# Node bias moved from an accumulating matmul to a per-node vector update; accumulator clearing and index loads re-spread over engines and semaphores

A Trainium2 kernel in raw Bass, reviewed for correctness before it was run.

## The reference

~~~python
import numpy as np
import jax
import jax.numpy as jnp
def _softmax(x, axis=-1):
    return jax.nn.softmax(x, axis=axis)
def _gelu(x):
    return jax.nn.gelu(x, approximate=True)
def _silu(x):
    return jax.nn.silu(x)
def _sigmoid(x):
    return jax.nn.sigmoid(x)
def _layernorm(x, axis=-1, eps=1e-05):
    m = jnp.mean(x, axis=axis, keepdims=True)
    v = jnp.var(x, axis=axis, keepdims=True)
    return (x - m) / jnp.sqrt(v + eps)
def _scatter_add(tgt, idx, src, axis=0):
    return tgt.at[idx].add(src)
def _segment_sum(src, seg, n):
    return jax.ops.segment_sum(src, seg, n)
kernel_name = 'mk_gnn_preln_d2_gnn_r8_4cfd62'
def setup_inputs(seed: int=0):
    np.random.seed(seed)
    _w = jnp.asarray
    def _rec_inputs():
        import jax
        import jax.numpy as jnp
        _gk = jax.random.key(seed)
        x = -0.0003713 + 1 * jax.random.normal(jax.random.fold_in(_gk, 1), (6250, 128), jnp.float32)
        src = jax.random.randint(jax.random.fold_in(_gk, 2), (200000,), 0, 6250, jnp.int32)
        dst = jnp.minimum((6250 * jax.random.uniform(jax.random.fold_in(_gk, 3), (200000,)) ** 2.0).astype(jnp.int32), 49999)
        _o = jnp.argsort(dst, stable=True)
        src = src[_o]
        dst = dst[_o]
        edge_attr_64 = 0.000102155 + 1.00015 * jax.random.normal(jax.random.fold_in(_gk, 11), (200000, 64), jnp.float32)
        edge_weight = jax.random.uniform(jax.random.fold_in(_gk, 13), (200000,), jnp.float32, 0.0, 0.999999)
        return (x, src, dst, edge_attr_64, edge_weight)
    x, src, dst, edge_attr_64, edge_weight = _rec_inputs()
    def _L0_gnn_setup():
        import jax, jax.numpy as jnp
        import numpy as np
        N_NODES = 12500
        N_EDGES = 62500
        IN_CH = 128
        EDGE_CH = 64
        def _glorot(key, shape):
            fan_in, fan_out = (shape[0], shape[1])
            lim = (6.0 / (fan_in + fan_out)) ** 0.5
            return jax.random.uniform(key, shape, jnp.float32, -lim, lim)
        key = jax.random.key(seed)
        ks = jax.random.split(key, 14)
        x = jax.random.normal(ks[0], (N_NODES, IN_CH), jnp.float32)
        edge_index = jax.random.randint(ks[1], (2, N_EDGES), 0, N_NODES, jnp.int64)
        edge_attr = jax.random.normal(ks[2], (N_EDGES, EDGE_CH), jnp.float32)
        timestamps = jax.random.uniform(ks[3], (N_EDGES,), jnp.float32)
        We1 = _glorot(ks[4], (EDGE_CH, 2 * EDGE_CH))
        be1 = jnp.zeros((2 * EDGE_CH,), jnp.float32)
        We2 = _glorot(ks[5], (2 * EDGE_CH, IN_CH))
        be2 = jnp.zeros((IN_CH,), jnp.float32)
        Wt = _glorot(ks[6], (1, IN_CH))
        bt = jnp.zeros((IN_CH,), jnp.float32)
        Wn1 = _glorot(ks[7], (2 * IN_CH, IN_CH))
        bn1 = jnp.zeros((IN_CH,), jnp.float32)
        Wn2 = _glorot(ks[8], (IN_CH, IN_CH))
        bn2 = jnp.zeros((IN_CH,), jnp.float32)
        return {'x': x, 'edge_index': edge_index, 'edge_attr': edge_attr, 'timestamps': timestamps, 'We1': We1, 'be1': be1, 'We2': We2, 'be2': be2, 'Wt': Wt, 'bt': bt, 'Wn1': Wn1, 'bn1': bn1, 'Wn2': Wn2, 'bn2': bn2}
    _L0_gnn_all = _L0_gnn_setup()
    _L0_gnn_in = {k: v for k, v in _L0_gnn_all.items() if k in ('We1', 'be1', 'We2', 'be2', 'Wt', 'bt', 'Wn1', 'bn1', 'Wn2', 'bn2')}
    del _L0_gnn_all
    def _L1_gnn_setup():
        import jax, jax.numpy as jnp
        import numpy as np
        N_NODES = 6250
        key = jax.random.key(seed)
        ks = jax.random.split(key, 5)
        d_in, d_out = (128, 128)
        x = jax.random.normal(ks[0], (N_NODES, d_in), dtype=jnp.float32)
        edge_index = jax.random.randint(ks[1], (2, 100000), 0, N_NODES, dtype=jnp.int64)
        W1 = jax.random.normal(ks[2], (d_in, d_out), dtype=jnp.float32) * (1.0 / np.sqrt(d_in))
        b1 = jnp.zeros((d_out,), dtype=jnp.float32)
        W2 = jax.random.normal(ks[3], (d_out, d_out), dtype=jnp.float32) * (1.0 / np.sqrt(d_out))
        b2 = jnp.zeros((d_out,), dtype=jnp.float32)
        return {'x': x, 'edge_index': edge_index, 'W1': W1, 'b1': b1, 'W2': W2, 'b2': b2}
    _L1_gnn_all = _L1_gnn_setup()
    _L1_gnn_in = {k: v for k, v in _L1_gnn_all.items() if k in ('W1', 'b1', 'W2', 'b2')}
    del _L1_gnn_all
    return {'x': x, 'src': src, 'dst': dst, 'edge_attr_64': edge_attr_64, 'edge_weight': edge_weight, 'L0_gnn_We1': _L0_gnn_in['We1'], 'L0_gnn_be1': _L0_gnn_in['be1'], 'L0_gnn_We2': _L0_gnn_in['We2'], 'L0_gnn_be2': _L0_gnn_in['be2'], 'L0_gnn_Wt': _L0_gnn_in['Wt'], 'L0_gnn_bt': _L0_gnn_in['bt'], 'L0_gnn_Wn1': _L0_gnn_in['Wn1'], 'L0_gnn_bn1': _L0_gnn_in['bn1'], 'L0_gnn_Wn2': _L0_gnn_in['Wn2'], 'L0_gnn_bn2': _L0_gnn_in['bn2'], 'L1_gnn_W1': _L1_gnn_in['W1'], 'L1_gnn_b1': _L1_gnn_in['b1'], 'L1_gnn_W2': _L1_gnn_in['W2'], 'L1_gnn_b2': _L1_gnn_in['b2']}
def reference(x, src, dst, edge_attr_64, edge_weight, L0_gnn_We1, L0_gnn_be1, L0_gnn_We2, L0_gnn_be2, L0_gnn_Wt, L0_gnn_bt, L0_gnn_Wn1, L0_gnn_bn1, L0_gnn_Wn2, L0_gnn_bn2, L1_gnn_W1, L1_gnn_b1, L1_gnn_W2, L1_gnn_b2):
    import jax
    import jax.numpy as jnp
    def _L0_gnn_ref(x, edge_index, edge_attr, timestamps, We1, be1, We2, be2, Wt, bt, Wn1, bn1, Wn2, bn2):
        import jax, jax.numpy as jnp
        import numpy as np
        N_NODES = 12500
        N_EDGES = 62500
        IN_CH = 128
        EDGE_CH = 64
        def _glorot(key, shape):
            fan_in, fan_out = (shape[0], shape[1])
            lim = (6.0 / (fan_in + fan_out)) ** 0.5
            return jax.random.uniform(key, shape, jnp.float32, -lim, lim)
        ts = timestamps[:, None]
        ef = jax.nn.relu(edge_attr @ We1 + be1) @ We2 + be2
        tw = jax.nn.sigmoid(ts @ Wt + bt)
        ef = ef * tw
        row, col = (edge_index[0], edge_index[1])
        combined = jnp.concatenate([x[row], ef], axis=1)
        msg = jax.nn.relu(combined @ Wn1 + bn1) @ Wn2 + bn2
        out = jax.ops.segment_sum(msg, col, num_segments=x.shape[0])
        return out + x
    def _L1_gnn_ref(x, edge_index, W1, b1, W2, b2):
        import jax, jax.numpy as jnp
        import numpy as np
        N_NODES = 6250
        src, dst = (edge_index[0], edge_index[1])
        agg = jax.ops.segment_sum(x[src], dst, num_segments=x.shape[0])
        h = x + agg
        h = jax.nn.relu(h @ W1 + b1)
        h = h @ W2 + b2
        return jax.nn.relu(h)
    edge_index = jnp.stack([src, dst])
    h = jnp.maximum(_layernorm(x, axis=-1), 0.0)
    x = x + _L0_gnn_ref(h, edge_index, edge_attr_64, edge_weight, L0_gnn_We1, L0_gnn_be1, L0_gnn_We2, L0_gnn_be2, L0_gnn_Wt, L0_gnn_bt, L0_gnn_Wn1, L0_gnn_bn1, L0_gnn_Wn2, L0_gnn_bn2)
    h = jnp.maximum(_layernorm(x, axis=-1), 0.0)
    x = x + _L1_gnn_ref(h, edge_index, L1_gnn_W1, L1_gnn_b1, L1_gnn_W2, L1_gnn_b2)
    return x
_drawn_inputs = setup_inputs
def setup_inputs(seed=0):
    import zlib
    import numpy as np
    out = dict(_drawn_inputs(seed))
    spreads = {'L0_gnn_be1': (0.0, 0.1),
     'L0_gnn_be2': (0.0, 0.1),
     'L0_gnn_bt': (0.0, 0.65),
     'L0_gnn_bn1': (0.0, 0.1),
     'L0_gnn_bn2': (0.0, 0.1),
     'L1_gnn_b1': (0.0, 2.0),
     'L1_gnn_b2': (0.0, 2.0)}
    factors = {'edge_weight': 45.774, 'L0_gnn_Wt': 7.198}
    for name, (base, spread) in spreads.items():
        noise = np.random.default_rng([zlib.crc32(name.encode()), seed]).standard_normal(out[name].shape)
        drawn = base * np.exp(spread * noise) if base else spread * noise
        out[name] = jnp.asarray(drawn.astype(out[name].dtype))
    for name, factor in factors.items():
        out[name] = (out[name] * factor).astype(out[name].dtype)
    return out
~~~

## The kernel before

This version passed the check below.

Parts that the change does not touch are left out, as marked.

~~~python
from contextlib import ExitStack
import concourse.bass as bass
from concourse import mybir
F32 = mybir.dt.float32
F32R = mybir.dt.float32r
BF16 = mybir.dt.bfloat16
F16 = mybir.dt.float16
I32 = mybir.dt.int32
ALU = mybir.AluOpType
ACT = mybir.ActivationFunctionType
AX = mybir.AxisListType
P = 128
D = 128
K_EDGE = 64
N_NODES = 6250
N_EDGES = 200000
EPS = 1e-5
NT = -(-N_NODES // P)
GT = 7
NG = NT // GT
N_PAD = NT * P
assert NG * GT == NT
TB = 4
BLK = TB * P
RING = 4
NPAIR = -(-N_EDGES // (2 * BLK * RING)) * RING
NBODY = NPAIR // RING
NB = 2 * NPAIR
NTILE = NB * TB
E_PAD = NTILE * P
W_LOG2 = 6
W = 1 << W_LOG2
ACC = N_PAD + W
NBP = 98
NBJ = NB // NBP
assert NBP * NBJ == NB
MAX_SWEEPS = N_PAD // W + 1
FULL_TILES = N_EDGES // P
TAIL = N_EDGES % P
assert TAIL in (0, 32, 64, 96)
CW = 10
CK = CW * NT
VT = 6
VH = VT // 2
CB = 5
NCB = 26
NWIN = CB * NCB
NH = NWIN // 2
C_NODES = NWIN * CW
assert CB > RING and NCB % 2 == 0 and CK <= 512 and NWIN % 2 == 0 and NH <= P and NCB < NBODY
ROUND = 1.5 * 2.0 ** 23
VISIT = 2048
MAX_VISITS = -(-NTILE // VT)
assert NTILE <= VISIT and VISIT * (MAX_VISITS + 1) < 2 ** 24
NP3 = 3
ZK = NP3 * NP3
def gnn_program(nc, x, ea, ew, src, src_tiles, dst_tiles, dst_blocks, We1, be1, We2, be2, Wt, bt, Wn1, bn1, Wn2, bn2,
                W1, b1, W2, b2, out):
    ctx = ExitStack()
    with ctx:
        def sb(name, shape, dt=F32):
            return ctx.enter_context(nc.sbuf_tensor(name, shape, dt))
        def sem(name):
            return ctx.enter_context(nc.semaphore(name))
        def dram(name, shape, dt=F32):
            return nc.dram_tensor(name, shape, dt, kind="Internal").ap()
        table0 = dram("table0", (N_PAD, D))
        table1 = dram("table1", (N_PAD, NP3 * D), BF16)
        ew_rows = dram("ew_rows", (ZK, E_PAD), BF16)
        base_d = dram("base_d", (NB,), I32)
# ... lines 71 to 73 left out
        win_d = dram("win_d", (NWIN,), I32)
        xs = sb("xs", [P, NT, D])
        nodes = sb("nodes", [P, NT, D])
        acc = sb("acc", [P, 2, ACC])
        stats = sb("stats", [P, NT, 6])
        mean = sb("mean", [P, NT])
        half = sb("half", [P, NT])
        var = sb("var", [P, NT])
        rstd = sb("rstd", [P, NT])
        shift = sb("shift", [P, NT])
        we1 = sb("we1", [P, D])
        we2 = sb("we2", [P, D])
        wn1a = sb("wn1a", [P, D])
        wn1b = sb("wn1b", [P, D])
        wn2 = sb("wn2", [P, D])
        w1 = sb("w1", [P, D])
        w2 = sb("w2", [P, D])
        cols = sb("cols", [P, 4])
        be1_c, be2_c, bt_c, b1_c = (cols[:, i:i + 1] for i in range(4))
        bn1_r = sb("bn1_r", [P, D])
        bn2_r = sb("bn2_r", [P, D])
        b2_r = sb("b2_r", [P, D])
        wt_f = sb("wt_f", [ZK, D])
# ... lines 97 to 100 left out
        EC = E_PAD // P
        CROW = CB * CW
        HOT = VT * (P + CK) // 2
        sizes = [EC, NP3 * EC // 2, RING * BLK, RING * BLK, 2 * BLK]
        arena = sb("arena", [P, max(sum(sizes), 2 * (NTILE + VT) + 2 * NT * CROW + HOT)])
        cuts = [sum(sizes[:i]) for i in range(len(sizes) + 1)]
        ew_f, ew_p, ea_s, ew_s, hid = (arena[:, a:b] for a, b in zip(cuts, cuts[1:]))
# ... lines 108 to 115 left out
        src_i = rel_add.bitcast(I32)
        c_sums = [arena[:, at + j * NT * CROW:at + (j + 1) * NT * CROW].rearrange("p (a n) -> p a n", a=NT) for j in (0, 1)]
        at += 2 * NT * CROW
        hot_src = arena[:, at:at + VT * P // 2].bitcast(BF16).rearrange("p (t c) -> p t c", t=VT)
        at += VT * P // 2
        hot_key = arena[:, at:at + VT * CK // 2].bitcast(BF16).rearrange("p (t c) -> p t c", t=VT)
        c_rows = sb("c_rows", [CROW, D])
        dst_t = sb("dst_t", [P, NTILE], I32)
        least = sb("least", [NBP, NBJ], I32)
        great = sb("great", [NBP, NBJ], I32)
# ... lines 126 to 141 left out
        idx = sb("idx", [P, RING, 2 * TB], I32)
        RROW = RING * 2 * TB * D
        big = sb("big", [P, RROW * NP3 // 2])
        assert RROW * NP3 // 2 == RROW + 2 * TB * D + 2 * BLK
        rows = big[:, 0:RROW].rearrange("p (u q t d) -> p u q t d", u=RING, q=2, t=TB)
        msg_flat = big[:, RROW:RROW + 2 * TB * D]
        msg = msg_flat.rearrange("p (q t d) -> p q t d", q=2, t=TB)
        tw = big[:, RROW + 2 * TB * D:RROW + 2 * TB * D + 2 * BLK].rearrange("p (q c) -> p q c", q=2)
        rows1 = big[:, :].bitcast(BF16).rearrange("p (u q t i d) -> p u q t i d", u=RING, q=2, t=TB, i=NP3)
        counts = [big[0:1, s * GT * D:(s + 1) * GT * D].rearrange("p (t d) -> p t d", t=GT) for s in (0, 1)]
        parts = big[:, 0:2 * GT * D * NP3 // 2].bitcast(BF16).rearrange("p (s t i d) -> p s t i d", s=2, t=GT, i=NP3)
        left = big[:, GT * D * NP3:GT * D * NP3 + GT * D].rearrange("p (t d) -> p t d", t=GT)
        ef = sb("ef", [P, 2, BLK])
        half_at = RROW + 2 * TB * D - GT * D
        stages, stages2 = ([a[:, 0:GT * D].rearrange("p (t d) -> p t d", t=GT) for a in pair] for pair in (
            (big[:, RROW + 2 * TB * D:], big[:, half_at:]),
            (ef[:, :, :].rearrange("p q c -> p (q c)"), big[:, half_at - GT * D:])))
        assert NBJ * BLK + 2 * NB <= half_at - GT * D and GT * D * (NP3 + 1) <= RROW + 2 * TB * D
        dst_b = big[0:NBP, 0:NBJ * BLK].bitcast(I32).rearrange("p (j c) -> p j c", j=NBJ)
        cand_row, span_row = big[0:1, NBJ * BLK:NBJ * BLK + NB], big[0:1, NBJ * BLK + NB:NBJ * BLK + 2 * NB].bitcast(I32)
        acc_flat = acc[:, :, :].rearrange("p s n -> p (s n)")
        tleast_all, tgreat_all = (acc_flat[:, i * NTILE:(i + 1) * NTILE].bitcast(I32) for i in (0, 1))
        meets, firsts = (acc_flat[:, i * NTILE:(i + 1) * NTILE] for i in (2, 3))
        tile_up = ew_f
        assert 4 * NTILE <= 2 * ACC and NTILE == EC
        hot = sb("hot", [P, 2, TB, W], F32R)
        hot1 = sb("hot1", [P, 2, TB, W], BF16)
        BANK = 512
        ps = ctx.enter_context(nc.psum_tensor("ps", [P, 8 * BANK], F32))
# ... lines 171 to 176 left out
        p_c = [ps[:, q * BANK:q * BANK + CK] for q in (0, 1)]
        p_cs = ps[0:CROW, 2 * BANK:2 * BANK + D]
        p_cst = ps[:, 3 * BANK:3 * BANK + CROW]
        p_turn, p_prod = ([ps[:, q * BANK:q * BANK + GT * D].rearrange("p (t d) -> p t d", t=GT) for q in pair]
                          for pair in ((0, 4), (2, 6)))
        ident = sb("ident", [P, P])
        x_loaded = [sem(f"x_loaded{g}") for g in range(NG)]
        params_loaded = sem("params_loaded")
        dst_loaded = sem("dst_loaded")
        ew_loaded = sem("ew_loaded")
        consts_made = sem("consts_made")
        base_made = sem("base_made")
        base_stored = sem("base_stored")
        base_loaded = sem("base_loaded")
        sweeps_made = sem("sweeps_made")
        ew_split = sem("ew_split")
        ew_stored = sem("ew_stored")
        wt_placed = sem("wt_placed")
        pool_chain = sem("pool_chain")
# ... lines 196 to 221 left out
        msg_made = sem("msg_made")
        acc_added = sem("acc_added")
        hot_made = sem("hot_made")
        rel_made = sem("rel_made")
        rel1_made = sem("rel1_made")
        windows_moved = sem("windows_moved")
        x1_stats = sem("x1_stats")
        out_chain = sem("out_chain")
        acc_staged = sem("acc_staged")
        upd_mm = sem("upd_mm")
        x1_made = sem("x1_made")
        normed1 = sem("normed1")
        staged1 = sem("staged1")
        turned1 = sem("turned1")
        acc1_made = sem("acc1_made")
        idx1_loaded = [sem(f"idx1_loaded{u}") for u in range(RING)]
        gathered1 = [[sem(f"gathered1{u}{q}") for q in (0, 1)] for u in range(RING)]
        slot1_free = sem("slot1_free")
        hot1_made = sem("hot1_made")
# ... lines 241 to 264 left out
        N_PARAMS = 16
# ... lines 266 to 272 left out
            return nc.s_assert_within(start + b, 0, NBODY - 1,
                                      skip_runtime_bounds_check_because="b ends at NBODY - start")
        def group(ap, g):
            return ap[:, bass.ds(g * GT, GT)]
        def acc_group(g, which=0):
            v = acc[:, which, 0:N_PAD].rearrange("f (p t) -> f t p", t=NT)
            return v[:, bass.ds(g * GT, GT), :]
        @block.sync
        def _(sp):
            for g in range(NG):
                sp.dma_start(xs[:, g * GT:(g + 1) * GT, :],
                             x[:, g * GT * D:(g + 1) * GT * D].rearrange("p (t d) -> p t d", d=D))\
                  .then_inc(x_loaded[g], 16)
                if g == 0:
                    sp.dma_start(dst_b, dst_blocks).then_inc(dst_loaded, 16)
                    sp.dma_start(ew_f, ew).then_inc(ew_loaded, 16)
                    sp.dma_start(dst_t[:, :], dst_tiles).then_inc(dst_loaded, 16)
            for to, of in ((wn1a, Wn1[0:D, :]), (wn1b, Wn1[D:2 * D, :]), (we2, We2), (wn2, Wn2), (w1, W1), (w2, W2)):
                sp.dma_start(to[:, :], of).then_inc(params_loaded, 16)
            for q in (0, 1):
                sp.dma_start(we1[q * K_EDGE:(q + 1) * K_EDGE, :], We1).then_inc(params_loaded, 16)
            with nc.allow_non_contiguous_dma(reason="four bias columns"):
                for i, b in enumerate((be1, be2, bt, b1)):
                    sp.dma_start(cols[:, i:i + 1], b.rearrange("(p a) -> p a", a=1)).then_inc(params_loaded, 16)
            for to, b in ((bn1_r, bn1), (bn2_r, bn2), (b2_r, b2)):
                sp.dma_start(to[:, :], b.rearrange("(a d) -> a d", a=1).to_broadcast([P, D])).then_inc(params_loaded, 16)
            sp.dma_start(wt_f[:, :], Wt.to_broadcast([ZK, D])).then_inc(params_loaded, 16)
# ... lines 300 to 322 left out
            sweeps, start, total, bodies = load_params(sp)
            t0 = table0.rearrange("(p t) d -> p t d", t=NT)
            with sp.Fori(0, NG) as g:
                sp.wait_ge(nodes_made, g + 1)
# ... lines 327 to 338 left out
                        sp.dma_start(ew_s[:, u, :, :], ew_v[:, bass.ds(pair, 1), :, :].rearrange("k a q c -> k (a q) c"))\
                          .then_inc(in_loaded[u], 16)
            sp.wait_ge(win_made, 2)
            for h in (0, 1):
                sp.dma_start(win_d[h * NH:(h + 1) * NH].rearrange("(p a) -> p a", a=1), win_i[0:NH, h:h + 1])\
                  .then_inc(win_stored, 16)
            sp.wait_ge(win_stored, 32)
            sp.dma_start(win_row[:, :], win_d.rearrange("(a n) -> a n", a=1)).then_inc(win_loaded, 16)
            sp.wait_ge(acc_added, sweeps * NB)
            sp.dma_start(src_i, src_tiles).then_inc(src_loaded, 16)
            t1 = table1.rearrange("(p t) d -> p t d", t=NT)
            for g in range(NG):
                sp.wait_ge(parts_made, g + 1)
                sp.dma_start(t1[:, g * GT:(g + 1) * GT, :], parts[:, g % 2].rearrange("p t i d -> p t (i d)"))\
                  .then_inc(table1_stored[g % 2], 16)
            body = sp.alloc_register("body")
            sp.reg_mov(body, 0)
            with sp.Fori(0, sweeps) as s:
                with sp.Fori(0, bodies) as b:
# ... lines 358 to 365 left out
            with sp.Fori(0, NG) as g:
                sp.wait_ge(out_made, g + 1)
                sp.dma_start(ov[:, bass.ds(g * GT, GT), :], xs[:, bass.ds(g * GT, GT), :]).then_inc(out_stored, 16)
            sp.wait_ge(out_stored, 16 * NG)
        @block.gpsimd
        def _(pool):
            pool.memset(ident[:, :], 0.0).then_inc(consts_made, 1)
            pool.memset(ones[:, :].bitcast(F32), 1.0).then_inc(consts_made, 1)
            pool.iota(iota_s[:, :], pattern=[[1, W]], base=0, channel_multiplier=0,
                      allow_small_or_imprecise_dtypes=True).then_inc(consts_made, 1)
            for to, pattern, base, step in ((iota_b, [[1, P]], 0, 0), (iota_k, [[1, CK]], 0, 0),
                                            (blk_up, [[1, NB]], 1, 0),
                                            (win_low, [[0, 1]], 0, CW), (win_off, [[CK, NWIN]], 0, 0)):
                pool.iota(to[:, :], pattern=pattern, base=base, channel_multiplier=step,
                          allow_small_or_imprecise_dtypes=True).then_inc(consts_made, 1)
            pool.memset(zeros[:, :], 0.0).then_inc(consts_made, 1)
            pool.wait_ge(consts_made, 9)
            pool.affine_select(out=ident[:, :], in_=ident[:, :], compare_op=ALU.not_equal, fill=1.0,
                               base=0, pattern=[[-1, P]], channel_multiplier=1).then_inc(consts_made, 1)
            pool.wait_ge(ew_loaded, 16)
            n = 0
            for whole, pieces in ((ew_f, ew_p), (wt_f[:, :], wt_p[:, :, :])):
                if n:
                    pool.wait_ge(params_loaded, 16 * N_PARAMS)
                for i in range(NP3):
                    last = pool.tensor_copy(pieces[:, i, :], whole)
                    if i < NP3 - 1:
                        last.then_inc(pool_chain, 1)
                        pool.wait_ge(pool_chain, n + 1)
                        pool.tensor_tensor(whole, whole, pieces[:, i, :], ALU.subtract).then_inc(pool_chain, 1)
                        pool.wait_ge(pool_chain, n + 2)
                        n += 2
                last.then_inc(ew_split, 1)
            pool.wait_ge(ew_split, 2)
            pool.iota(tile_up, pattern=[[1, NTILE]], base=1, channel_multiplier=0,
                      allow_small_or_imprecise_dtypes=True).then_inc(tile_up_made, 1)
            pool.wait_ge(sweeps_made, 1)
            sweeps, start, total, bodies = load_params(pool)
            def gathers(table, to, loaded, free, landed, times):
                with pool.Fori(0, times) as b:
                    for u in range(RING):
                        pool.wait_ge(free, b * RING + u + 1)
                        pool.wait_ge(loaded[u], b * 16 + 16)
                        pool.sem_inc(pairs_begun, 1)
                        for q in (0, 1):
                            for t in range(TB):
                                at = q * TB + t
                                pool.indirect_dma_start(
                                    to(u, q, t), None, table,
                                    bass.IndirectOffsetOnAxis(ap=idx[:, u, at:at + 1], axis=0))\
                                    .then_inc(landed[u][q], 16)
            pool.wait_ge(table0_stored, 16 * NG)
            gathers(table0, lambda u, q, t: rows[:, u, q, t, :], idx_loaded, slot_free, gathered, sweeps * NBODY)
            for g in range(NG):
                pool.wait_ge(normed1, g + 1)
                if g >= 2:
                    pool.wait_ge(turned1, g - 1)
                pool.tensor_copy((stages2[0], stages[0])[g % 2], nodes[:, g * GT:(g + 1) * GT, :]).then_inc(staged1, 1)
            for s in (0, 1):
                pool.wait_ge(table1_stored[s], 16 * ((NG + 1 - s) // 2))
            gathers(table1, lambda u, q, t: rows1[:, u, q, t].rearrange("p i d -> p (i d)"), idx1_loaded, slot1_free, gathered1, total)
        @block.scalar
        def _(act):
# ... lines 429 to 433 left out
            for g in range(NG):
# ... lines 435 to 437 left out
                for t in range(g * GT, (g + 1) * GT):
                    i = act.activation(stages[g % 2][:, t - g * GT, :], xs[:, t, :], ACT.Relu,
                                       bias=shift[:, t:t + 1], scale=rstd[:, t:t + 1])
                i.then_inc(normed, 1)
# ... lines 442 to 468 left out
            with act.Fori(1, sweeps * NBODY) as b:
                for u in range(RING):
                    pair_step(b, u, False)
            message(0, sweeps * NB)
            message(1, sweeps * NB)
            act.wait_ge(acc_added, sweeps * NB)
            for g in range(NG):
                if g >= 2:
                    act.wait_ge(upd_mm, g - 1)
                act.activation(counts[g % 2], acc_group(g, 1)[0:1], ACT.Copy).then_inc(acc_staged, 1)
                act.activation(stages[g % 2], acc_group(g), ACT.Copy).then_inc(acc_staged, 1)
            root(2)
            act.wait_ge(stats_made, 2)
            for g in range(NG):
                for u in range(GT):
                    t = g * GT + u
                    i = act.activation(nodes[:, t, :],
                                       xs[:, t, :], ACT.Relu,
                                       bias=shift[:, t:t + 1], scale=rstd[:, t:t + 1])
                i.then_inc(normed1, 1)
                act.wait_ge(normed1, g + 1)
                if g >= 2:
                    act.wait_ge(table1_stored[g % 2], 16 * (g // 2))
                act.activation(parts[:, g % 2, :, 0, :], nodes[:, g * GT:(g + 1) * GT, :], ACT.Copy).then_inc(parts_first, 1)
            def move_windows(k, half, windows):
                for i in windows:
                    act.wait_ge(c_built, k * CB + i + 1)
                    act.activation(c_sums[half].rearrange("p a (i n) -> p i n a", i=CB)[:, i, :, :],
                                   p_c[(half * CB + i) % 2].rearrange("p (n a) -> p n a", a=NT), ACT.Copy).then_inc(c_moved, 1)
            def move_rows(batches):
                act.wait_ge(c_done, batches + 1)
                act.activation(c_rows[:, :], p_cs, ACT.Copy).then_inc(c_staged, 1)
            move_windows(0, 0, range(CB))
            with act.Fori(0, (NCB - 2) // 2) as kk:
# ... lines 503 to 513 left out
            for g in range(NG):
                act.wait_ge(hid2_mm, g + 1)
                if g >= 2:
                    act.wait_ge(out_mm, g - 1)
                act.activation(stages[g % 2], p_turn[g % 2], ACT.Relu, bias=b1_c).then_inc(hid2_made, 1)
        @block.tensor
        def _(pe):
# ... lines 521 to 541 left out
            def weight_product(u, q):
                pe.matmul(p_z, wt9[:, :], ew_s[:, u, q, :], start=True, stop=True).then_inc(z_done, 1)
            def hidden_product(u, q):
                k = slice(q * K_EDGE, (q + 1) * K_EDGE)
                pe.matmul(p_hid[q], we1[k, :], ea_s[k, u, :], start=True, stop=True).then_inc(hid_mm, 1)
            def edge_product(q, n):
                pe.wait_ge(hid_made, n)
                pe.matmul(p_ef[q], we2[:, :], hid[:, q, :], start=True, stop=True).then_inc(ef_mm, 1)
            def message_product(q, n):
                pe.wait_ge(ef_made, n)
                for t in range(TB):
                    i = pe.matmul(p_pre[q][:, t * D:(t + 1) * D], ef[:, q, t * P:(t + 1) * P], wn1b[:, :],
                                  start=True, stop=True)
                i.then_inc(pre_mm, 1)
            def aggregate(n):
# ... lines 557 to 580 left out
            pe.wait_ge(wt_placed, 16 * NP3)
            pe.wait_ge(nodes_made, NG)
            for u in range(RING):
                pair_step(0, u, u == 0)
            with pe.Fori(1, sweeps * NBODY) as b:
                for u in range(RING):
                    pair_step(b, u, False)
            aggregate(sweeps * NB)
            for g in range(NG):
                pe.wait_ge(acc_staged, 2 * g + 2)
                if g >= 2:
                    pe.wait_ge(x1_made, g - 1)
                for u in range(GT):
                    pe.matmul(p_prod[g % 2][:, u, :], stages[g % 2][:, u, :], wn2[:, :], start=True, stop=False)
                    i = pe.matmul(p_prod[g % 2][:, u, :], counts[g % 2][:, u, :], bn2_r[0:1, :], start=False, stop=True)
                i.then_inc(upd_mm, 1)
            for g in range(NG):
                pe.wait_ge(staged1, g + 1)
                if g >= 2:
                    pe.wait_ge(acc1_made, g - 1)
                for u in range(GT):
                    i = pe.transpose(p_turn[g % 2][:, u, :], (stages2[0], stages[0])[g % 2][:, u, :], ident[:, :])
                i.then_inc(turned1, 1)
            pe.wait_ge(acc1_made, NG)
# ... lines 605 to 619 left out
            def count_window(k, half, i):
                entry = pe.value_load(win_row[0:1, bass.ds(k + i * NCB, 1)], min_val=0, max_val=VISIT * (MAX_VISITS + 1) - 1)
                visits = nc.s_assert_within(entry // VISIT, 1, MAX_VISITS, skip_runtime_bounds_check_because="the entry's form")
                pe.wait_ge(c_moved, k * CB + i + 1)
                pe.matmul(p_c[(half * CB + i) % 2], zeros[:, 0:P], zeros[:, :], start=True, stop=False, skip_group_check=True)
                with pe.Fori(0, visits):
                    used = pe.snap(seen, min_val=0, max_val=NWIN * MAX_VISITS * 2)
                    for h in (0, 1):
                        pe.wait_ge(c_hot, used + (h + 1))
                        for t in range(h * VH, h * VH + VH):
                            m = pe.matmul(p_c[(half * CB + i) % 2], hot_src[:, t, :], hot_key[:, t, :], start=False, stop=True,
                                          skip_group_check=True)
                        m.then_inc(c_hot_free, 1)
                    pe.reg_add(seen, seen, 2)
# ... lines 634 to 661 left out
            with pe.Fori(0, (NCB - 2) // 2) as kk:
                for j in (0, 1):
                    batch(kk * 2 + (1 + j), (1 + j) % 2, False)
            batch(NCB - 1, (NCB - 1) % 2, False)
            for i in range(CB - 1):
                row_sums(NCB, (NCB - 1) % 2, i)
# ... lines 668 to 672 left out
            for g in range(NG + 1):
                if g < NG:
                    h = acc_group(g)
                    if g >= 2:
                        pe.wait_ge(hid2_made, g - 1)
                    pe.matmul(p_turn[g % 2][:, 0:4, :], w1[:, :], h[:, 0:4, :], start=True, stop=True)
                    pe.matmul(p_turn[g % 2][:, 4:GT, :], w1[:, :], h[:, 4:GT, :], start=True, stop=True)\
                      .then_inc(hid2_mm, 1)
                m = g - 1
                if m >= 0:
# ... lines 683 to 685 left out
                    for u in range(GT):
                        i = pe.matmul(p_prod[m % 2][:, u, :], stages[m % 2][:, u, :], w2[:, :], start=True, stop=True)
                    i.then_inc(out_mm, 1)
        @block.vector
        def _(dve):
            step = [0]
            def chain(instruction):
                step[0] += 1
                return instruction.then_inc(dve_chain, 1)
            def settle():
                dve.wait_ge(dve_chain, step[0])
            chain(dve.memset(stats[:, :, :], 0.0))
            chain(dve.memset(acc_flat[:, 4 * NTILE:2 * ACC], 0.0))
            dve.wait_ge(dst_loaded, 32)
            by_tile = dst_b.rearrange("p j (t c) -> p j t c", t=TB)
            chain(dve.tensor_reduce(tleast[:, :, :], by_tile, AX.X, ALU.min))
            chain(dve.tensor_reduce(tgreat[:, :, :], by_tile, AX.X, ALU.max))
            settle()
            chain(dve.tensor_reduce(least[:, :], tleast[:, :, :], AX.X, ALU.min))
            dve.tensor_reduce(great[:, :], tgreat[:, :, :], AX.X, ALU.max).then_inc(base_made, 2)
            def layer_norm_scales(which):
                m_even, s_even, m_odd, s_odd = (stats[:, :, i] for i in (1, 2, 4, 5))
                chain(dve.tensor_tensor(mean[:, :], m_even, m_odd, ALU.add))
                chain(dve.tensor_tensor(half[:, :], m_even, m_odd, ALU.subtract))
                chain(dve.tensor_tensor(var[:, :], s_even, s_odd, ALU.add))
                settle()
                chain(dve.tensor_scalar(mean[:, :], mean[:, :], 0.5, None, ALU.mult))
                chain(dve.tensor_scalar(half[:, :], half[:, :], 0.5, None, ALU.mult))
                settle()
                chain(dve.tensor_tensor(half[:, :], half[:, :], half[:, :], ALU.mult))
                settle()
                chain(dve.scalar_tensor_tensor(out=var[:, :], in0=var[:, :], scalar=1.0 / D, in1=half[:, :],
                                               op0=ALU.mult, op1=ALU.add))
                settle()
                dve.tensor_scalar(var[:, :], var[:, :], EPS, None, ALU.add).then_inc(var_made, 1)
# ... lines 721 to 723 left out
                dve.scalar_tensor_tensor(out=shift[:, :], in0=mean[:, :], scalar=-1.0, in1=rstd[:, :],
                                         op0=ALU.mult, op1=ALU.mult).then_inc(stats_made, 1)
            for g in range(NG):
                dve.wait_ge(x_loaded[g], 16)
                for t in range(g * GT, (g + 1) * GT):
                    i = dve.bn_stats(stats[:, t, :], xs[:, t, :])
            chain(i)
            settle()
# ... lines 732 to 751 left out
            settle()
            dve.tensor_tensor(params[:, 2:3], params[:, 3:4], params[:, 0:1], ALU.mult).then_inc(sweeps_made, 1)
            dve.wait_ge(params_loaded, 16 * N_PARAMS)
            bn1_g = bn1_r[:, :].rearrange("p (a d) -> p a d", a=1).to_broadcast([P, GT, D])
            for g in range(NG + 1):
                if g < NG:
                    x_g = xs[:, g * GT:(g + 1) * GT, :]
                    dve.wait_ge(normed, g + 1)
                    dve.tensor_tensor(x_g, x_g, stages[g % 2], ALU.add).then_inc(xh_made, 1)
                    dve.wait_ge(turned, g + 1)
                    if g >= 2:
# ... lines 763 to 765 left out
                if m >= 0:
                    dve.wait_ge(prod_made, m + 1)
                    dve.tensor_tensor(nodes[:, m * GT:(m + 1) * GT, :], p_prod[m % 2], bn1_g, ALU.add)\
                       .then_inc(nodes_made, 1)
            dve.wait_ge(sweeps_made, 1)
# ... lines 771 to 773 left out
            def first_windows():
                chain(dve.tensor_copy(base_now[:, :], base_all[0:1, :]))
                chain(dve.tensor_tensor(rel[:, :].rearrange("p (n t) -> p n t", t=TB),
                                        dst_t[:, :].rearrange("p (n t) -> p n t", t=TB),
                                        base_all[:, :].rearrange("p (n a) -> p n a", a=1).to_broadcast([P, NB, TB]),
                                        ALU.subtract))
                settle()
                chain(dve.memset(rel[:, FULL_TILES + (TAIL > 0):NTILE], -float(2 * N_PAD)))
                if TAIL:
                    chain(dve.memset(rel[TAIL:P, FULL_TILES:FULL_TILES + 1], -float(2 * N_PAD)))
                settle()
            def next_windows(done, n):
                dve.tensor_scalar(rel[:, :], rel[:, :], float(W), None, ALU.subtract).then_inc(done, 1)
                dve.tensor_scalar(base_now[:, :], base_now[:, :], W, N_PAD, ALU.add, ALU.min).then_inc(done, 1)
                dve.wait_ge(done, n * 2 + 2)
                dve.sem_inc(windows_moved, 1)
            iota_t = p_iota.rearrange("p (a w) -> p a w", a=1).to_broadcast([P, TB, W])
            def one_hot(to, b, u, q):
                at = b * (RING * 2 * TB) + (2 * u + q) * TB
                r = rel[:, bass.ds(at, TB)].rearrange("p (t a) -> p t a", a=1).to_broadcast([P, TB, W])
                return dve.tensor_tensor(to[:, q, :, :], iota_t, r, ALU.is_equal)
            first_windows()
            dve.sem_inc(slot_free, RING)
            w = slice(0, NH)
            low, high, first, last, n = (win_n[w, i:i + 1] for i in range(5))
            dve.wait_ge(tile_ends_loaded, 32)
            dve.wait_ge(tile_up_made, 1)
            for h in (0, 1):
                chain(dve.tensor_scalar(low, win_low[w, :], float(h * NH * CW), None, ALU.add))
                chain(dve.tensor_scalar(high, win_low[w, :], float(h * NH * CW + CW - 1), None, ALU.add))
                settle()
                chain(dve.tensor_scalar(meets[w, :], tleast_all[w, :], high, None, ALU.is_le))
                settle()
                chain(dve.scalar_tensor_tensor(out=meets[w, :], in0=tgreat_all[w, :], scalar=low, in1=meets[w, :],
                                               op0=ALU.is_ge, op1=ALU.mult))
                settle()
                chain(dve.scalar_tensor_tensor(out=firsts[w, :], in0=tile_up[w, :], scalar=-float(NTILE + 1), in1=meets[w, :],
                                               op0=ALU.add, op1=ALU.mult))
                settle()
                chain(dve.tensor_reduce(first, firsts[w, :], AX.X, ALU.min))
                chain(dve.tensor_tensor(meets[w, :], meets[w, :], tile_up[w, :], ALU.mult))
                settle()
                chain(dve.tensor_reduce(last, meets[w, :], AX.X, ALU.max))
# ... lines 817 to 821 left out
                settle()
                chain(dve.tensor_scalar(n, n, 1.0 / VT, 0.5 - 0.5 / VT, ALU.mult, ALU.add))
                settle()
                chain(dve.tensor_scalar(n, n, ROUND, None, ALU.add))
                settle()
                chain(dve.tensor_scalar(n, n, ROUND, None, ALU.subtract))
                settle()
                chain(dve.tensor_scalar(n, n, 1.0, float(VISIT), ALU.max, ALU.mult))
                settle()
                dve.tensor_tensor(win_i[w, h:h + 1], n, first, ALU.add).then_inc(win_made, 1)
            chain(dve.memset(acc_flat[:, 0:4 * NTILE], 0.0))
            chain(dve.memset(p_agg, 0.0))
            def window_base(blk):
                return dve.value_load(base_now[0:1, bass.ds(blk, 1)], min_val=0, max_val=N_PAD)
            def add_sums(total, blk, pairs):
                starts = [window_base(blk + q) for q in (0, 1)]
                dve.wait_ge(agg_mm, pairs)
                for q, at in enumerate(starts):
                    to = acc[:, :, bass.ds(at, W)]
                    dve.wait_ge(acc_added, total + q)
                    dve.tensor_tensor(to, p_agg[:, q, :, :], to, ALU.add).then_inc(acc_added, 1)
            def pair_step(s, b, u, first):
                total = s * NB + b * (2 * RING) + 2 * u
                for q in (0, 1):
                    dve.wait_ge(ef_mm, total + q + 1)
                    dve.wait_ge(tw_made, total + q + 1)
                    dve.scalar_tensor_tensor(out=ef[:, q, :], in0=p_ef[q], scalar=be2_c, in1=tw[:, q, :],
                                             op0=ALU.add, op1=ALU.mult).then_inc(ef_made, 1)
                if not first:
                    add_sums(total - 2, b * (2 * RING) + 2 * u - 2, s * NPAIR + b * RING + u)
# ... lines 852 to 861 left out
            with dve.Fori(0, sweeps) as s:
                for u in range(RING):
                    pair_step(s, 0, u, u == 0)
                with dve.Fori(1, NBODY) as b:
                    for u in range(RING):
                        pair_step(s, b, u, False)
                add_sums(s * NB + NB - 2, NB - 2, s * NPAIR + NPAIR)
                dve.wait_ge(acc_added, s * NB + NB)
                next_windows(rel_made, s)
            for g in range(NG):
                x_g = xs[:, g * GT:(g + 1) * GT, :]
                dve.wait_ge(upd_mm, g + 1)
                dve.tensor_tensor(x_g, x_g, p_prod[g % 2], ALU.add).then_inc(x1_made, 1)
                dve.wait_ge(x1_made, g + 1)
                for t in range(g * GT, (g + 1) * GT):
                    i = dve.bn_stats(stats[:, t, :], xs[:, t, :])
                i.then_inc(x1_stats, 1)
            dve.wait_ge(x1_stats, NG)
            layer_norm_scales(2)
            for g in range(NG):
                dve.wait_ge(parts_first, g + 1)
                if g:
                    dve.wait_ge(parts_made, g)
# ... lines 885 to 891 left out
                dve.wait_ge(turned1, g + 1)
                dve.tensor_copy(acc_group(g), p_turn[g % 2]).then_inc(acc1_made, 1)
            first_windows()
            chain(dve.tensor_copy(p_iota, iota_s[:, :]))
            settle()
            dve.wait_ge(acc1_made, NG)
            def add_sums1(batches, total, blk, pairs):
# ... lines 899 to 901 left out
                for q, at in enumerate(starts):
                    to = acc[:, 0, bass.ds(at, W)]
                    dve.wait_ge(acc1_added, total + q)
                    dve.tensor_tensor(to, p_agg[:, q, 0, :], to, ALU.add).then_inc(acc1_added, 1)
# ... lines 906 to 996 left out
            for g in range(NG):
                x_g, y = xs[:, g * GT:(g + 1) * GT, :], stages2[g % 2]
                dve.wait_ge(out_mm, g + 1)
                dve.tensor_tensor(y, p_prod[g % 2], b2_g, ALU.add).then_inc(out_chain, 1)
                dve.wait_ge(out_chain, g + 1)
                dve.scalar_tensor_tensor(out=x_g, in0=y, scalar=0.0, in1=x_g, op0=ALU.max, op1=ALU.add)\
                   .then_inc(out_made, 1)
def kernel(x, src, dst, edge_attr_64, edge_weight, **w):
# ... lines 1005 to 1028 left out
    args = {k: nc.dram_tensor(f"in_{k}", a.shape, mybir.dt.from_np(a.dtype), kind="ExternalInput").ap()
            for k, a in arrays.items()}
    out = nc.dram_tensor("out", (P, NT * D), F32, kind="ExternalOutput").ap()
# ... lines 1032 to 1035 left out
~~~

## The change

The change takes the `bn2` term out of the layer-0 update matmuls. One DMA spreads the per-node edge counts from partition 0 of `acc` into `count_n`, and the vector engine adds `count * bn2` to `xs` while the tensor engine works on the products. That removes one fp32 matmul per node tile and one scalar copy per group. At the start, clearing the upper part of `acc` moves to GpSimd, `dst_b` is loaded first, and `dst_t` gets its own semaphore so that the block minima and maxima start sooner.

~~~diff
--- before.py
+++ after.py
@@ -79,8 +79,9 @@
         mean = sb("mean", [P, NT])
         half = sb("half", [P, NT])
         var = sb("var", [P, NT])
         rstd = sb("rstd", [P, NT])
+        count_n = sb("count_n", [P, NT])
         shift = sb("shift", [P, NT])
         we1 = sb("we1", [P, D])
         we2 = sb("we2", [P, D])
         wn1a = sb("wn1a", [P, D])
@@ -147,9 +148,8 @@
         msg_flat = big[:, RROW:RROW + 2 * TB * D]
         msg = msg_flat.rearrange("p (q t d) -> p q t d", q=2, t=TB)
         tw = big[:, RROW + 2 * TB * D:RROW + 2 * TB * D + 2 * BLK].rearrange("p (q c) -> p q c", q=2)
         rows1 = big[:, :].bitcast(BF16).rearrange("p (u q t i d) -> p u q t i d", u=RING, q=2, t=TB, i=NP3)
-        counts = [big[0:1, s * GT * D:(s + 1) * GT * D].rearrange("p (t d) -> p t d", t=GT) for s in (0, 1)]
         parts = big[:, 0:2 * GT * D * NP3 // 2].bitcast(BF16).rearrange("p (s t i d) -> p s t i d", s=2, t=GT, i=NP3)
         left = big[:, GT * D * NP3:GT * D * NP3 + GT * D].rearrange("p (t d) -> p t d", t=GT)
         ef = sb("ef", [P, 2, BLK])
         half_at = RROW + 2 * TB * D - GT * D
@@ -182,8 +182,9 @@
         ident = sb("ident", [P, P])
         x_loaded = [sem(f"x_loaded{g}") for g in range(NG)]
         params_loaded = sem("params_loaded")
         dst_loaded = sem("dst_loaded")
+        dst_tiles_loaded = sem("dst_tiles_loaded")
         ew_loaded = sem("ew_loaded")
         consts_made = sem("consts_made")
         base_made = sem("base_made")
         base_stored = sem("base_stored")
@@ -227,8 +228,11 @@
         windows_moved = sem("windows_moved")
         x1_stats = sem("x1_stats")
         out_chain = sem("out_chain")
         acc_staged = sem("acc_staged")
+        counts_moved = sem("counts_moved")
+        x1_chain = sem("x1_chain")
+        acc_zeroed = sem("acc_zeroed")
         upd_mm = sem("upd_mm")
         x1_made = sem("x1_made")
         normed1 = sem("normed1")
         staged1 = sem("staged1")
@@ -278,16 +282,16 @@
             v = acc[:, which, 0:N_PAD].rearrange("f (p t) -> f t p", t=NT)
             return v[:, bass.ds(g * GT, GT), :]
         @block.sync
         def _(sp):
+            sp.dma_start(dst_b, dst_blocks).then_inc(dst_loaded, 16)
             for g in range(NG):
                 sp.dma_start(xs[:, g * GT:(g + 1) * GT, :],
                              x[:, g * GT * D:(g + 1) * GT * D].rearrange("p (t d) -> p t d", d=D))\
                   .then_inc(x_loaded[g], 16)
                 if g == 0:
-                    sp.dma_start(dst_b, dst_blocks).then_inc(dst_loaded, 16)
                     sp.dma_start(ew_f, ew).then_inc(ew_loaded, 16)
-                    sp.dma_start(dst_t[:, :], dst_tiles).then_inc(dst_loaded, 16)
+                    sp.dma_start(dst_t[:, :], dst_tiles).then_inc(dst_tiles_loaded, 16)
             for to, of in ((wn1a, Wn1[0:D, :]), (wn1b, Wn1[D:2 * D, :]), (we2, We2), (wn2, Wn2), (w1, W1), (w2, W2)):
                 sp.dma_start(to[:, :], of).then_inc(params_loaded, 16)
             for q in (0, 1):
                 sp.dma_start(we1[q * K_EDGE:(q + 1) * K_EDGE, :], We1).then_inc(params_loaded, 16)
@@ -344,8 +348,9 @@
                   .then_inc(win_stored, 16)
             sp.wait_ge(win_stored, 32)
             sp.dma_start(win_row[:, :], win_d.rearrange("(a n) -> a n", a=1)).then_inc(win_loaded, 16)
             sp.wait_ge(acc_added, sweeps * NB)
+            sp.dma_start(count_n[:, :], acc[0:1, 1, 0:N_PAD].rearrange("a (p t) -> a p t", t=NT)).then_inc(counts_moved, 16)
             sp.dma_start(src_i, src_tiles).then_inc(src_loaded, 16)
             t1 = table1.rearrange("(p t) d -> p t d", t=NT)
             for g in range(NG):
                 sp.wait_ge(parts_made, g + 1)
@@ -398,8 +403,9 @@
                 last.then_inc(ew_split, 1)
             pool.wait_ge(ew_split, 2)
             pool.iota(tile_up, pattern=[[1, NTILE]], base=1, channel_multiplier=0,
                       allow_small_or_imprecise_dtypes=True).then_inc(tile_up_made, 1)
+            pool.memset(acc_flat[:, 4 * NTILE:2 * ACC], 0.0).then_inc(acc_zeroed, 1)
             pool.wait_ge(sweeps_made, 1)
             sweeps, start, total, bodies = load_params(pool)
             def gathers(table, to, loaded, free, landed, times):
                 with pool.Fori(0, times) as b:
@@ -474,9 +480,8 @@
             act.wait_ge(acc_added, sweeps * NB)
             for g in range(NG):
                 if g >= 2:
                     act.wait_ge(upd_mm, g - 1)
-                act.activation(counts[g % 2], acc_group(g, 1)[0:1], ACT.Copy).then_inc(acc_staged, 1)
                 act.activation(stages[g % 2], acc_group(g), ACT.Copy).then_inc(acc_staged, 1)
             root(2)
             act.wait_ge(stats_made, 2)
             for g in range(NG):
@@ -586,14 +591,13 @@
                 for u in range(RING):
                     pair_step(b, u, False)
             aggregate(sweeps * NB)
             for g in range(NG):
-                pe.wait_ge(acc_staged, 2 * g + 2)
+                pe.wait_ge(acc_staged, g + 1)
                 if g >= 2:
                     pe.wait_ge(x1_made, g - 1)
                 for u in range(GT):
-                    pe.matmul(p_prod[g % 2][:, u, :], stages[g % 2][:, u, :], wn2[:, :], start=True, stop=False)
-                    i = pe.matmul(p_prod[g % 2][:, u, :], counts[g % 2][:, u, :], bn2_r[0:1, :], start=False, stop=True)
+                    i = pe.matmul(p_prod[g % 2][:, u, :], stages[g % 2][:, u, :], wn2[:, :], start=True, stop=True)
                 i.then_inc(upd_mm, 1)
             for g in range(NG):
                 pe.wait_ge(staged1, g + 1)
                 if g >= 2:
@@ -694,10 +698,9 @@
                 return instruction.then_inc(dve_chain, 1)
             def settle():
                 dve.wait_ge(dve_chain, step[0])
             chain(dve.memset(stats[:, :, :], 0.0))
-            chain(dve.memset(acc_flat[:, 4 * NTILE:2 * ACC], 0.0))
-            dve.wait_ge(dst_loaded, 32)
+            dve.wait_ge(dst_loaded, 16)
             by_tile = dst_b.rearrange("p j (t c) -> p j t c", t=TB)
             chain(dve.tensor_reduce(tleast[:, :, :], by_tile, AX.X, ALU.min))
             chain(dve.tensor_reduce(tgreat[:, :, :], by_tile, AX.X, ALU.max))
             settle()
@@ -791,8 +794,9 @@
             def one_hot(to, b, u, q):
                 at = b * (RING * 2 * TB) + (2 * u + q) * TB
                 r = rel[:, bass.ds(at, TB)].rearrange("p (t a) -> p t a", a=1).to_broadcast([P, TB, W])
                 return dve.tensor_tensor(to[:, q, :, :], iota_t, r, ALU.is_equal)
+            dve.wait_ge(dst_tiles_loaded, 16)
             first_windows()
             dve.sem_inc(slot_free, RING)
             w = slice(0, NH)
             low, high, first, last, n = (win_n[w, i:i + 1] for i in range(5))
@@ -829,8 +833,9 @@
                 chain(dve.tensor_scalar(n, n, 1.0, float(VISIT), ALU.max, ALU.mult))
                 settle()
                 dve.tensor_tensor(win_i[w, h:h + 1], n, first, ALU.add).then_inc(win_made, 1)
             chain(dve.memset(acc_flat[:, 0:4 * NTILE], 0.0))
+            dve.wait_ge(acc_zeroed, 1)
             chain(dve.memset(p_agg, 0.0))
             def window_base(blk):
                 return dve.value_load(base_now[0:1, bass.ds(blk, 1)], min_val=0, max_val=N_PAD)
             def add_sums(total, blk, pairs):
@@ -867,12 +872,22 @@
                         pair_step(s, b, u, False)
                 add_sums(s * NB + NB - 2, NB - 2, s * NPAIR + NPAIR)
                 dve.wait_ge(acc_added, s * NB + NB)
                 next_windows(rel_made, s)
+            dve.wait_ge(counts_moved, 16)
+            def add_bias(g):
+                for t in range(g * GT, (g + 1) * GT):
+                    i = dve.scalar_tensor_tensor(out=xs[:, t, :], in0=bn2_r[:, :], scalar=count_n[:, t:t + 1],
+                                                 in1=xs[:, t, :], op0=ALU.mult, op1=ALU.add)
+                i.then_inc(x1_chain, 1)
+            add_bias(0)
             for g in range(NG):
                 x_g = xs[:, g * GT:(g + 1) * GT, :]
                 dve.wait_ge(upd_mm, g + 1)
+                dve.wait_ge(x1_chain, g + 1)
                 dve.tensor_tensor(x_g, x_g, p_prod[g % 2], ALU.add).then_inc(x1_made, 1)
+                if g < NG - 1:
+                    add_bias(g + 1)
                 dve.wait_ge(x1_made, g + 1)
                 for t in range(g * GT, (g + 1) * GT):
                     i = dve.bn_stats(stats[:, t, :], xs[:, t, :])
                 i.then_inc(x1_stats, 1)
~~~

## The check

The check is the build for the chip, then a run in the instruction-level simulator with its race detector on. The run must end, and the outputs must be finite and agree with the reference within bounds. The ways it can end:

A. it passes
B. a data race: two accesses to the same memory (SBUF, PSUM or DRAM) that nothing orders, a PSUM bank conflict among them
C. a semaphore race: a wait that different increments can meet, or an increment or clear that is not ordered with a wait and can change what the wait sees
D. deadlock or hang: instructions wait on each other for ever, whether the build finds the cycle, the simulator stops, or the run times out
E. NaN or inf turns up in an output or on the way
F. wrong values: finite, but they differ from the reference by more than the check allows
G. a read of memory that was never written or still holds another tile's data, or an access out of bounds
H. the build refuses the kernel: no space, an operand or instruction that the hardware rules do not allow, or a check of the builder such as low-precision accumulation
I. the chip stops the program with an error

## The review, before the run

Constants: NT = 49, NG = 7, GT = 7, N_PAD = 6272, NB = 392, NTILE = 1568, ACC = 6336. So 4*NTILE = 6272 = N_PAD and 2*ACC = 12672.

**Count DMA (least trusted).** `sp.dma_start(count_n[:, :], acc[0:1, 1, 0:N_PAD].rearrange("a (p t) -> a p t", t=NT))` moves a [1, 128, 49] source into a [128, 49] destination.
- Both hold 6272 elements in the same order, but the ranks differ. The other DMAs shown match shapes exactly, so a strict builder check would refuse this one.
- Addressing is sound. The source stays on partition 0 and steps along its row, and the destination steps partitions in dim 0. This respects the Trainium skill's DMA page, which takes partitions from dim 0 alone.
- Layout: `acc_group` uses "f (p t) -> f t p", so node = p*49 + t. `count_n[p, t]` therefore matches `xs[p, t, :]`.
- Order: SP issues it after `sp.wait_ge(acc_added, sweeps * NB)`, and ACT only reads `acc` at that time. DVE holds at `dve.wait_ge(counts_moved, 16)` before any later write of `acc`. One DMA gives 16, which matches the wait.

**xs update.**
- `add_bias(g)` increments `x1_chain` once, on the last of seven tiles. `add_bias(0)` precedes the loop and `add_bias(g+1)` runs under `if g < NG - 1`. The value is therefore g+1 at `dve.wait_ge(x1_chain, g + 1)`, and 7 at the end.
- Putting the increment on the last instruction of a batch follows the existing `x1_stats` pattern.
- `add_bias(g+1)` writes a different group from the one `bn_stats` reads.
- The earlier `xs` writes (`xh_made`) lie behind DVE's own waits on `acc_added`.
- `bn2_r` is broadcast to all 128 partitions and lies behind `params_loaded`.
- All operands start at partition 0, and the scalar is an fp32 [P, 1].

**acc clearing.**
- GpSimd clears columns 6272 to 12672, and DVE still clears 0 to 6272, so the union is all of `acc`.
- The scratch views `tleast_all`, `tgreat_all`, `meets` and `firsts` end at 6272, so they are disjoint from the GpSimd write.
- `dve.wait_ge(acc_zeroed, 1)` precedes every `add_sums`. ACT and SP inherit that order through `acc_added`.
- Nothing could have used this region as scratch earlier, because the old version cleared it once at the start.

**Deadlock.**
- The GpSimd memset comes before `pool.wait_ge(sweeps_made, 1)` and needs only the ew and parameter loads, so there is no cycle with DVE.
- Before the count DMA, the visible SP waits concern work from the first pass and `win_made`. None needs DVE progress beyond `counts_moved`.

**dst loads.**
- `dst_loaded` now gets 16 and is waited at 16.
- `dst_tiles_loaded` gets 16 and is waited immediately before `first_windows()`, the first visible reader of `dst_t`.
- A left-out wait on `dst_loaded` at 32 would hang, but no such reader is apparent.

**acc_staged, PE and PSUM.**
- ACT now increments once per group, and PE waits for `g + 1`.
- ACT still waits `upd_mm` g-1 before reusing a stage, and PE still waits `x1_made` g-1 before reusing `p_prod`.
- Each update matmul is now its own start/stop group. Per the skill's PSUM page, start clears accumulation bits and not neighbouring data, so the seven 128-column slices in two banks stay intact.
- Dropping `counts` also removes a user of the `big` region that `parts` later takes.

**Space.** `count_n` costs 196 bytes per partition. A rough sum of the allocations gives about 207 KB against about 213 KB usable. Part of the list is not visible, so a small risk remains. Four more semaphores leave the total under the 256 on the core, of which some are reserved.

**Numerics.** The result is (x + h + count*bn2) + agg@Wn2 in fp32, with exact integer counts. The order of additions changes, and the product count*bn2 moves from the tensor engine to the vector engine. Padded edges add to no node's count, because they carry `rel` = -2*N_PAD.

Chances: A 84, B 3, C 1, D 3, E 1, F 2, G 1, H 4, I 1.
Forecast: A.

## The result

The version passed the check.

## Which parts matter

Each of these was run through the same check:

- the change without its part at lines 287 to 402 (from `sp.dma_start(dst_b, dst_blocks).then_inc(dst_loaded, 16)`) of the kernel before: failed with a data race ("RaceCondition: Single-core race (core 0) / WRITE(big) without proper synchronization with prior op WRITE(big) that updates dst_loaded to 16, but this WRITE only waited on dst_loaded >= 0. Both are SDMA packets (numbered per (queue, engine) ring, over the whole run, in the order their producers registered them): prior is packets on HWDGE queue of SP (qSPDynamicHW) engines 0,1,2,3,4,5,6,7,8,9,10,11,12,13 (#0 on engine 0); current is packets on HWDGE queue of SP (qSPDynamicHW) engines 0,1,2,3,4,5,6,7,8,9,10,11,12,13 (#2 on engine 0): same ring (engine 0), b")

## Why

The version passed the check. Each risky place named below is closed by a line of code, and one run with a part left out bears on the index loads.

**Load of `dst_b`.** The change adds `sp.dma_start(dst_b, dst_blocks).then_inc(dst_loaded, 16)` before the loop over groups and removes the same line under `if g == 0:`. The left-out part starts at that removal. Counted by the hunk's line numbers, the run without it keeps the new load at the top and also the old one inside the loop.

SP then issues `dst_b` (#0), `xs` group 0 (#1) and `dst_b` again (#2). That fits the message, which names packets #0 and #2 of one ring, both "WRITE(big)". The engines fit as well: `dst_b` has 98 partitions, and the largest divisor of 98 up to 16 is 14, hence engines 0 to 13. As the Trainium skill's page "DMA: Bandwidth & Descriptors" says, a later transfer on one queue may finish its write before an earlier one, so being issued later is no protection. In the full version `dst_b` is written by one load only.

**Semaphores of the two loads.** `dst_loaded` now has one producer, so `dve.wait_ge(dst_loaded, 16)` can be met only by the full `dst_b` load. `dst_t` counts on `dst_tiles_loaded`, awaited just before `first_windows()`. Had `dst_t` stayed on `dst_loaded` while the wait fell to 16, increments of both loads could have made up the 16 with `dst_b` incomplete (not run by itself; the run above has this too, but the double load was reported).

**Counts.** SP issues the `count_n` load after `sp.wait_ge(acc_added, sweeps * NB)`, so the sums are final. DVE holds at `dve.wait_ge(counts_moved, 16)` before it reads `count_n`. Its later printed writes of `acc`, from `p_turn` and in `add_sums1`, go to plane 0, while the load reads plane 1. Both sides hold 6272 elements in the order node = p*49 + t, which is the order of `xs` and of `acc_group`. In the order of a "(t p)" split all but the first and last of the 6272 entries would belong to another node (not run).

**Update of `xs`.** `add_bias(g)` raises `x1_chain` by one, so group g finds g + 1 at `dve.wait_ge(x1_chain, g + 1)`. The call for g + 1 stands between the update of group g and its `bn_stats`, and it touches another group. The guard `if g < NG - 1` keeps the tile index within 49.

**Clearing `acc`.** GpSimd clears from column 4*NTILE = 6272, and DVE clears below it. The scratch views end at 6272. `dve.wait_ge(acc_zeroed, 1)` comes before the sweeps. Without that wait the first sums could meet the clear on another engine (not run).

**PE and ACT.** One increment of `acc_staged` per group matches `pe.wait_ge(acc_staged, g + 1)`. Leaving the old `2 * g + 2` would have asked for 14 in the last group, where ACT gives 7 (not run).

**What is not settled.** The left-out part runs on to line 402, so it also takes away the `dst_tiles_loaded` increment, the count load and the GpSimd clear. Their waits would then have no producer, but the race was reported first. The run therefore says nothing about those three pieces one by one. It shows that the load may not be issued twice without a wait, not that loading `dst_b` first is needed for correctness. No timing is shown.

## On a chip

The pass shows ordering and values in the simulator; nothing shown reports a run on a chip. Whether the count load, which reads 128 runs of 196 bytes from one partition, costs less time than the matmuls and copies it replaces is left open.

## The review in hindsight

The forecast of A was right. The deciding steps were matching the increments of each new or changed semaphore to its wait ("`dst_loaded` now gets 16 and is waited at 16") and placing the count load behind `acc_added`, with DVE held at `counts_moved`. The later writes of `acc` that it names there do not overlap the counts, since they go to the other plane.

It gave the least trust to the count load because of its [1, 128, 49] source against a [128, 49] destination. The build accepted that, and the layout work below it (node = p*49 + t) was the part that mattered for the values.

It left two conditions open: a wait on `dst_loaded` at 32 among the lines left out, and the space. The pass closes both.

One real weakness is the space estimate of about 207 KB against 213 KB. It gives no terms, so a reader cannot check it. The review also never remarks that `dst_b` is written by only one load, which is the property that the run with a part left out broke.

## What to carry to other kernels

When a load is moved earlier, check that the old one is gone: two DMAs into the same bytes on one queue, with no wait for the first before the second, are a race even though they are issued in order. When one semaphore is split in two, recount the producers of each and find the wait that now guards each reader. When a run with a part left out fails, work out which lines remained before taking it as proof that every line in that part was needed.
